# A change to a kernel

A Trainium2 kernel in Tile for eight cores. Each change is traced through the code before it is run; then its result is given, and at the end why.

## The inputs

From the reference program:

~~~python
kernel_name = 'mk_conv_seq_d2_conv_nchw256_b52492'
def setup_float32(seed: int = 0):
    np.random.seed(seed)
    _w = jnp.asarray
    def _rec_inputs():
        import jax
        import jax.numpy as jnp
        _gk = jax.random.key(0)
        x = -0.0005207 + 1.001 * jax.random.normal(jax.random.fold_in(_gk, 1), (2, 256, 64, 64), jnp.float32)
        return x
    x = _rec_inputs()
    def _L0_conv_setup():
        import jax, jax.numpy as jnp
        import numpy as np
        C = 256
        NUM_HEADS = 4
        REDUCTION = 4
        RED = C // REDUCTION
        HEAD_DIM = RED // NUM_HEADS
        SCALE = HEAD_DIM ** (-0.5)
        LN_EPS = 1e-05
        key = jax.random.key(0)
        ks = jax.random.split(key, 9)
        B, H, W = (2, 64, 64)
        x = jax.random.normal(ks[0], (B, C, H, W), dtype=jnp.float32)
        norm_w = jnp.ones((C,), jnp.float32)
        norm_b = jnp.zeros((C,), jnp.float32)
        qkv_w = jax.random.normal(ks[1], (3 * RED, C), jnp.float32) * C ** (-0.5)
        out_w = jax.random.normal(ks[2], (C, RED), jnp.float32) * RED ** (-0.5)
        conv1_w = jax.random.normal(ks[3], (C // 2, C), jnp.float32) * C ** (-0.5)
        conv1_b = jax.random.normal(ks[4], (C // 2,), jnp.float32) * 0.01
        conv2_w = jax.random.normal(ks[5], (1, C // 2), jnp.float32) * (C // 2) ** (-0.5)
        conv2_b = jax.random.normal(ks[6], (1,), jnp.float32) * 0.01
        gamma = jnp.ones((1,), jnp.float32) * 0.5
        return {'x': x, 'norm_w': norm_w, 'norm_b': norm_b, 'qkv_w': qkv_w, 'out_w': out_w, 'conv1_w': conv1_w, 'conv1_b': conv1_b, 'conv2_w': conv2_w, 'conv2_b': conv2_b, 'gamma': gamma}
    _L0_conv_all = _L0_conv_setup()
    _L0_conv_in = {k: v for k, v in _L0_conv_all.items() if k in ('norm_w', 'norm_b', 'qkv_w', 'out_w', 'conv1_w', 'conv1_b', 'conv2_w', 'conv2_b', 'gamma', )}
    del _L0_conv_all
    def _L1_conv_setup():
        import jax, jax.numpy as jnp
        import numpy as np
        HEADS = 4
        key = jax.random.key(0)
        ks = jax.random.split(key, 5)
        return {'x': jax.random.normal(ks[0], (2, 256, 64, 64), dtype=jnp.float32), 'w_qkv': jax.random.normal(ks[1], (768, 256), dtype=jnp.float32) * 0.02, 'b_qkv': jax.random.normal(ks[2], (768,), dtype=jnp.float32) * 0.02, 'w_out': jax.random.normal(ks[3], (256, 256), dtype=jnp.float32) * 0.02, 'b_out': jax.random.normal(ks[4], (256,), dtype=jnp.float32) * 0.02}
    _L1_conv_all = _L1_conv_setup()
    _L1_conv_in = {k: v for k, v in _L1_conv_all.items() if k in ('w_qkv', 'b_qkv', 'w_out', 'b_out', )}
    del _L1_conv_all
    return {
        "x": x,
        "L0_conv_norm_w": _L0_conv_in["norm_w"],
        "L0_conv_norm_b": _L0_conv_in["norm_b"],
        "L0_conv_qkv_w": _L0_conv_in["qkv_w"],
        "L0_conv_out_w": _L0_conv_in["out_w"],
        "L0_conv_conv1_w": _L0_conv_in["conv1_w"],
        "L0_conv_conv1_b": _L0_conv_in["conv1_b"],
        "L0_conv_conv2_w": _L0_conv_in["conv2_w"],
        "L0_conv_conv2_b": _L0_conv_in["conv2_b"],
        "L0_conv_gamma": _L0_conv_in["gamma"],
        "L1_conv_w_qkv": _L1_conv_in["w_qkv"],
        "L1_conv_b_qkv": _L1_conv_in["b_qkv"],
        "L1_conv_w_out": _L1_conv_in["w_out"],
        "L1_conv_b_out": _L1_conv_in["b_out"],
    }
def setup_inputs():
    return {k: jnp.asarray(v).astype(jnp.bfloat16) for k, v in setup_float32(0).items()}
~~~

## The kernel

This version passes the check below. Parts that the changes do not touch are left out, as marked.

~~~python
from concourse import bass, mybir
from concourse.dve_ops import TENSOR_TENSOR_REDUCE
from concourse.masks import make_identity
from concourse.kernels.custom_comms.mesh import tile_mesh_allgather_device
BF = mybir.dt.bfloat16
I32 = mybir.dt.int32
F32 = mybir.dt.float32
ACT = mybir.ActivationFunctionType
ALU = mybir.AluOpType
AX = mybir.AxisListType
GROUPS = [list(range(8))]
K0_NORM2 = 100.0 / 16
Q0_MAX = 7.2
QK1_MAX = 3.0
class InOrder:
    def __init__(self, tc, engine):
        self._tc, self._engine = tc, engine
    def __getattr__(self, name):
        f = getattr(self._engine, name)
        def call(*a, **k):
            return self._tc.keep_in_program_order(f(*a, **k))
        return call
def input_shard_spec():
    return {}
def kernel(tc, ins, outs):
# ... lines 26 to 29 left out
    outr = out.rearrange("b (j p) h w -> b p j (h w)", p=128)
    with tc.sbuf_pool(name="const", bufs=1) as cp:
# ... lines 32 to 35 left out
      ):
# ... lines 37 to 39 left out
        def misc(shape, dt, name):
            return pp.tile(shape, dt, name=name, tag="misc", bufs=2)
        xall = dp.tile([128, 8, 2, 512], BF, name="xall")
        xown = dp.tile([128, 2, 512], BF, name="xown")
        def xch(b, j):
            return xall[:, j, :, :] if b == 0 else xown[:]
        def load_chunk(b, j):
            off = ((pid + j) % 8) * 512 if j else pid * 512
            nc.sync.dma_start(out=xch(b, j), in_=xr[b, :, :, bass.ds(off, 512)])
        wq0 = dp.tile([96, 2, 256], BF, name="wq0")
        nc.scalar.dma_start(out=wq0[:], in_=ins["L0_conv_qkv_w"].rearrange("(t p) c -> p t c", p=96))
        nwb = dp.tile([96, 256], BF, name="nwb")
        nc.scalar.dma_start(out=nwb[:], in_=ins["L0_conv_norm_w"][:].partition_broadcast(96))
        nbb = dp.tile([96, 256], BF, name="nbb")
# ... lines 54 to 57 left out
        ident = cp.tile([128, 128], BF, name="ident")
        make_identity(nc, ident[:])
        onec = cp.tile([128, 1], BF, name="onec")
        dve.memset(onec[:], 1.0)
        mhalf = cp.tile([128, 4], F32, name="mhalf")
        nc.gpsimd.memset(mhalf[:], -0.5)
        zero = dp.tile([128, 512], BF, name="zero")
        dve.memset(zero[:], 0.0)
        def keep_clock(n):
            pw = pp.tile([128, 2, 512], F32, name="s", tag="s", bufs=2)
            for i in range(n):
                pe.matmul(pw[:, i % 2, :], zero[:, 0:128], zero[:], start=True, stop=True)
        keep_clock(9)
        gam = cp.tile([128, 1], BF, name="gam")
        ow0 = dp.tile([128, 2, 64], BF, name="ow0")
        c1 = dp.tile([128, 256], BF, name="c1")
        b1 = cp.tile([128, 1], BF, name="b1")
        w2 = cp.tile([128, 1], BF, name="w2")
        b2 = cp.tile([128, 1], BF, name="b2")
        wqk = dp.tile([128, 3, 2, 256], BF, name="wqk")
        bq1 = cp.tile([128, 3, 2], BF, name="bq1")
        wo = dp.tile([128, 2, 4, 2, 64], BF, name="wo")
        bo = cp.tile([128, 2], BF, name="bo")
        def late_loads():
            ld = nc.sync.dma_start
            ld(out=gam[:], in_=ins["L0_conv_gamma"][:].partition_broadcast(128))
            ld(out=ow0[:], in_=ins["L0_conv_out_w"].rearrange("(t p) r -> p t r", p=128))
# ... lines 85 to 94 left out
            for dup in range(2):
                for t in range(2):
                    ld(out=wo[:, t, :, dup, :], in_=ins["L1_conv_w_out"][128 * t:128 * t + 128, :].rearrange("p (h r) -> p h r", h=4))
            ld(out=bo[:], in_=ins["L1_conv_b_out"].rearrange("(t p) -> p t", p=128))
        w1 = dp.tile([96, 2, 256], F32, name="w1")
        wm = cp.tile([96, 2], F32, name="wm")
        wc = dp.tile([96, 2, 256], BF, name="wc")
        wT = cp.tile([128, 2, 193], BF, name="wT")
        dve.memset(wT[:, :, 128:129], 1.0 / 256)
        kT0 = dp.tile([128, 8, 512], BF, name="kT0")
        v00 = dp.tile([128, 32, 4, 17], BF, name="v00")
        pay0 = dp.tile([128, 784], BF, name="kv1")
        gat0 = dp.tile([128, 8, 784], BF, name="kv1g")
        qT = [dp.tile([128, 3, 512], BF, name=f"qT{b}") for b in range(2)]
        stg = [dp.tile([128, 4, 4, 32], BF, name=f"stg{i}") for i in range(3)]
        qb = [dp.tile([128, 512], BF, name=f"qb{b}") for b in range(2)]
        n2 = dp.tile([128, 36, 4], F32, name="n2")
        lim = dp.tile([128, 7], F32, name="lim")
        met = dp.tile([128, 7], F32, name="met")
        padm = dp.tile([96, 4, 32], BF, name="padm")
        hm4 = dp.tile([128, 4], F32, name="hm4")
        hm = cp.tile([128, 3], F32, name="hm")
        def kdst(b, j):
            return kT0[:, j, :] if b == 0 else pay0[:, 0:512]
        def vdst(b, j):
            return v00[:, 4 * j:4 * j + 4, :, :] if b == 0 else pay0[:, 512:784].rearrange("p (k h d) -> p k h d", k=4, h=4)
        def k_l0(b, mt):
            i, k = divmod(mt, 4)
            return kT0[:, i, 128 * k:128 * k + 128] if b == 0 else gat0[:, i, 128 * k:128 * k + 128]
        def v_l0(b, mt, h):
            i, k = divmod(mt, 4)
            return v00[:, mt, h, :] if b == 0 else gat0[:, i, 512 + 68 * k + 17 * h:512 + 68 * k + 17 * h + 17]
        for i in range(3):
            dve.memset(stg[i][:], 0.0)
        dve.memset(padm[:], 0.0)
        dve.memset(v00[:, :, :, 16:17], 0.25)
        dve.memset(vdst(1, 0)[:, :, :, 16:17], 0.25)
        dve.tensor_reduce(hm4[:], ident[:].rearrange("p (h d) -> p h d", h=4), axis=AX.X, op=ALU.add)
        dve.tensor_copy(hm[:, 1:3], hm4[:].rearrange("p (a e) -> p e a", a=2)[:, 1, :])
        dve.tensor_add(hm[:, 0:1], hm4[:, 0:1], hm4[:, 2:3])
        qlo = cp.tile([128, 3], F32, name="qlo")
        qhi = cp.tile([128, 3], F32, name="qhi")
        dve.tensor_scalar_mul(qlo[:], hm[:], -Q0_MAX)
        dve.tensor_scalar_mul(qhi[:], hm[:], Q0_MAX)
        for t in range(2):
            dve.custom_op(TENSOR_TENSOR_REDUCE, out=w1[:, t, :], in0=wq0[:, t, :], in1=nwb[:], s0=0.0, s1=1.0, accum_out=wm[:, t:t + 1])
        dve.tensor_scalar_mul(wm[:], wm[:], 1.0 / 256)
        for t in range(2):
            dve.tensor_scalar(wc[:, t, :], w1[:, t, :], wm[:, t:t + 1], None, op0=ALU.subtract)
        xsq00 = wp.tile([128, 2, 512], BF, name="xsq", bufs=2)
        act.activation(xsq00[:], xch(0, 0), ACT.Square)
        pt = misc([128, 2, 192], BF, "pt")
        for ct in range(2):
            for t in range(2):
                pe.transpose(pt[:, ct, 96 * t:96 * t + 96], wc[:, t, 128 * ct:128 * ct + 128], ident[:96, :96])
        bcol = dp.tile([96, 2], F32, name="bcol")
        bcolb = dp.tile([96, 2], BF, name="bcolb")
        bqc = cp.tile([128, 1], F32, name="bqc")
        brow = cp.tile([128, 64], F32, name="brow")
        def bias(t):
            dve.custom_op(TENSOR_TENSOR_REDUCE, out=w1[:, t, :], in0=wq0[:, t, :], in1=nbb[:], s0=0.0, s1=1.0, accum_out=bcol[:, t:t + 1])
            dve.tensor_copy(bcolb[:, t:t + 1], bcol[:, t:t + 1])
        bias(0)
        dve.tensor_copy(padm[0:64, :, 0:16], ident[0:64, 0:64].rearrange("p (h d) -> p h d", h=4))
        dve.tensor_copy(wT[:, :, 0:128], pt[:, :, 64:192])
        dve.tensor_copy(wT[:, :, 129:193], pt[:, :, 0:64])
        def bias_q():
            pb = pp.tile([128, 1], F32, name="pbq", tag="acc", bufs=2)
            pe.matmul(pb[:], padm[:].rearrange("p h e -> p (h e)"), bcolb[:, 0:1], start=True, stop=True)
            dve.tensor_copy(bqc[:], pb[:])
        def bias_v():
            bb = dp.tile([96, 128], BF, name="bb")
            dve.tensor_copy(bb[:], bcol[:, 1:2].to_broadcast([96, 128]))
            pb = misc([128, 96], F32, "pb")
            pe.matmul(pb[:], bb[:], ident[:96, :96], start=True, stop=True)
            dve.tensor_copy(brow[:], pb[:, 32:96])
        def squares(xc):
            xsq = wp.tile([128, 2, 512], BF, name="xsq", bufs=2)
            dve.tensor_mul(xsq[:], xc, xc)
            return xsq
        def project(dst, xc, blks, cols):
            for i, blk in enumerate(blks):
                for ct in range(2):
                    pe.matmul(dst[:, i, :], xc[:, ct, 128 * blk:128 * blk + 128], wT[:, ct, cols], start=(ct == 0), stop=(ct == 1))
        def stats(xc, xsq):
            pst = misc([128, 4, 2], F32, "pst")
            for i, src in enumerate((xc, xsq)):
                for blk in range(4):
                    for ct in range(2):
                        pe.matmul(pst[:, blk, i:i + 1], src[:, ct, 128 * blk:128 * blk + 128], wT[:, ct, 128:129], start=(ct == 0), stop=(ct == 1))
            sx = wp.tile([128, 4], F32, name="sx")
            dve.tensor_copy(sx[:], pst[:, :, 0])
            msq = wp.tile([128, 4], F32, name="msq")
            dve.scalar_tensor_tensor(msq[:], sx[:], 16.0, sx[:], op0=ALU.mult, op1=ALU.mult)
            var = wp.tile([128, 4], F32, name="var")
            dve.scalar_tensor_tensor(var[:], pst[:, :, 1], 16.0, msq[:], op0=ALU.mult, op1=ALU.subtract)
            dve.tensor_scalar(var[:], var[:], 0.0, 16e-5, op0=ALU.max, op1=ALU.add)
            rst = wp.tile([128, 4], F32, name="rst", bufs=3)
            nc.gpsimd.tensor_tensor(rst[:], var[:], mhalf[:], op=ALU.pow)
            r2 = wp.tile([128, 4], F32, name="r2", bufs=3)
            nc.gpsimd.tensor_mul(r2[:], rst[:], rst[:])
            return rst, r2
        def scaled(dst, src, rst, lo=0, n=4):
            dve.tensor_mul(dst, src.rearrange("p k (h d) -> p k h d", h=4),
                           rst[:, lo:lo + n].unsqueeze(2).unsqueeze(3).to_broadcast([128, n, 4, 16]))
        def key_norms(pkv, n):
            kc = wp.tile([128, n, 64], BF, name=f"kc{n}", bufs=1)
            dve.tensor_copy(kc[:], pkv[:, :, 0:64])
            sq = wp.tile([128, n, 64], BF, name=f"ksq{n}", bufs=1)
            dve.tensor_mul(sq[:], kc[:], kc[:])
            nraw = wp.tile([128, n, 4], F32, name=f"nraw{n}")
            dve.tensor_reduce(nraw[:], sq[:].rearrange("p k (h d) -> p k h d", h=4), axis=AX.X, op=ALU.add)
            return nraw
        def key_scales(nraw, rst, r2, dst, lo=0, n=4):
            dve.tensor_mul(dst, nraw[:], r2[:, lo:lo + n].unsqueeze(2).to_broadcast([128, n, 4]))
            fk = wp.tile([128, n, 4], F32, name=f"fk{n}")
            dve.scalar_tensor_tensor(fk[:], dst, K0_NORM2, rst[:, lo:lo + n].unsqueeze(2).to_broadcast([128, n, 4]), op0=ALU.is_le, op1=ALU.mult)
            return fk
        def staged_keys(dst, pkv, fk, n=4):
            dve.tensor_mul(dst, pkv[:, :, 0:64].rearrange("p k (h d) -> p k h d", h=4), fk[:].unsqueeze(3).to_broadcast([128, n, 4, 16]))
        def turned(i, tag="misc"):
            pt = pp.tile([128, 512], BF, name="ptk", tag=tag, bufs=2)
            for blk in range(4):
                pe.transpose(pt[:, 128 * blk:128 * blk + 128], stg[i][:, blk, :, :].rearrange("p h d -> p (h d)"), ident[:])
            return pt
        def biased(b, pt):
            dve.tensor_scalar(qb[b][:], pt[:], 4.0, bqc[:, 0:1], op0=ALU.mult, op1=ALU.add)
        def masked(b, e):
            dve.tensor_scalar(qT[b][:, e, :], qb[b][:], qhi[:, e:e + 1], qlo[:, e:e + 1], op0=ALU.min, op1=ALU.max)
        KV = slice(0, 128)
        QC = slice(129, 193)
        def first_chunk():
            xc = xch(0, 0)
            rst, r2 = stats(xc, xsq00)
            pq = pp.tile([128, 4, 64], F32, name="pq0", tag="acc", bufs=2)
            project(pq, xc, range(4), QC)
            pkv = misc([128, 4, 128], F32, "pkv")
            project(pkv, xc, range(4), KV)
            bias_q()
            xsq01 = wp.tile([128, 2, 512], BF, name="xsq", bufs=2)
            act.activation(xsq01[:], xch(0, 1), ACT.Square)
            nraw = key_norms(pkv, 4)
            pend1 = stats(xch(0, 1), xsq01)
            keep_clock(5)
            scaled(stg[0][:, :, :, 0:16], pq[:], rst)
            ptq = turned(0, "acc")
            fk = key_scales(nraw, rst, r2, n2[:, 0:4, :])
            staged_keys(stg[1][:, :, :, 0:16], pkv, fk)
            biased(0, ptq)
            keep_clock(3)
            ptk = turned(1)
            act.copy(kdst(0, 0), ptk[:])
            masked(0, 0)
            masked(0, 1)
            masked(0, 2)
            scaled(vdst(0, 0)[:, :, :, 0:16], pkv[:, :, 64:128], rst)
            return pend1
        def chunk_gen(j, done=None):
            xc = xch(0, j)
            xsq = None if done else squares(xc)
            pkv = misc([128, 4, 128], F32, "pkv")
            project(pkv[:, 0:2, :], xc, (0, 1), KV)
            yield
            project(pkv[:, 2:4, :], xc, (2, 3), KV)
            nraw = key_norms(pkv, 4)
            yield
            rst, r2 = done or stats(xc, xsq)
            yield
            fk = key_scales(nraw, rst, r2, n2[:, 4 * j:4 * j + 4, :])
            staged_keys(stg[1][:, :, :, 0:16], pkv, fk)
            scaled(vdst(0, j)[:, :, :, 0:16], pkv[:, :, 64:128], rst)
            yield
            ptk = turned(1)
            dve.tensor_copy(kdst(0, j), ptk[:])
        def own1_gen():
            xc = xch(1, 0)
            xsq = squares(xc)
            yield
            rst, r2 = stats(xc, xsq)
            yield
            pq = misc([128, 4, 64], F32, "pq0")
            project(pq, xc, range(4), QC)
            scaled(stg[0][:, :, :, 0:16], pq[:], rst)
            yield
            for half in range(2):
                pkv = misc([128, 2, 128], F32, "pkv")
                project(pkv, xc, (2 * half, 2 * half + 1), KV)
                fk = key_scales(key_norms(pkv, 2), rst, r2, n2[:, 32 + 2 * half:34 + 2 * half, :], 2 * half, 2)
                staged_keys(stg[2][:, 2 * half:2 * half + 2, :, 0:16], pkv, fk, 2)
                scaled(vdst(1, 0)[:, 2 * half:2 * half + 2, :, 0:16], pkv[:, :, 64:128], rst, 2 * half, 2)
                yield
            ptk = turned(2)
            dve.tensor_copy(kdst(1, 0), ptk[:])
            yield
            share0()
            yield
            ptq = turned(0)
            biased(1, ptq)
            yield
            for e in range(3):
                masked(1, e)
            yield
        def share0():
            with tc.collective(replica_groups=GROUPS, shared_outs=[gat0[:]], sems=1) as cc:
                (recv,) = cc.sems
                n = cc.remote_dma_broadcast_einops(gat0[:], pay0[:], remote_sem=recv, repeat="R p f -> S p R f")
                cc.wait_inc(recv, n, acquire=[gat0[:]])
        flag = cp.tile([1, 1], I32, name="flag")
        o0 = {}
        acc0 = {}
        def s_l0(b, mt, hp):
            s = pp.tile([128, 2, 512], F32, name="s", tag="s", bufs=2)
            if hp == 0:
                pe.matmul(s[:, 0, 0:192], zero[:, 0:128], zero[:, 0:192], start=True, stop=True)
            for e in range(2):
                r = slice(0, 128) if hp else slice(64 * e, 64 * e + 64)
                pe.matmul(s[:, e, :], k_l0(b, mt)[r, :], qT[b][r, 1 + e if hp else 0, :], start=True, stop=True)
            return s
        def exp_(s, scale):
            p = wp.tile([128, 2, 512], BF, name="p", tag="p", bufs=4)
            act.activation(p[:], s[:], ACT.Exp, scale=scale)
            return p
        def av_l0(b, mt, hp, p):
            if mt == 0 and hp == 0:
                acc0[b] = pp.tile([128, 4, 4, 17], F32, name="acc0", tag="acc", bufs=2)
# ... lines 320 to 325 left out
            if mt == 31 and hp == 1:
                rs = wp.tile([128, 4, 4], F32, name="rs0")
                dve.reciprocal(rs[:], acc[:, :, :, 16])
                on = wp.tile([128, 4, 4, 16], F32, name="on0")
                dve.tensor_mul(on[:], acc[:, :, :, 0:16], rs[:].unsqueeze(3).to_broadcast([128, 4, 4, 16]))
                o0[b] = on
        owT = cp.tile([64, 2, 128], BF, name="owT")
        c1T = cp.tile([128, 2, 128], BF, name="c1T")
        wqT = cp.tile([128, 3, 2, 2, 128], BF, name="wqT")
        woT = cp.tile([128, 4, 2, 128], BF, name="woT")
        bvrow = cp.tile([128, 256], F32, name="bvrow")
        def turn_weights(*jobs):
            for dst, srcs in jobs:
                pt = misc([128, 2, 128], BF, "ptw")
                for k, src in enumerate(srcs):
                    pe.transpose(pt[:, k, :], src, ident[:])
                dve.tensor_copy(dst, pt[:])
                yield
        def weights0():
            dve.tensor_scalar_mul(ow0[:], ow0[:], gam[:, 0:1])
            yield
            pt = misc([64, 2, 128], BF, "pto")
            for t in range(2):
                pe.transpose(pt[:, t, :], ow0[:, t, :], ident[:])
            dve.tensor_copy(owT[:], pt[:])
            yield
            bias(1)
            yield from turn_weights((c1T[:], [c1[:, 128 * t:128 * t + 128] for t in range(2)]))
            bias_v()
        def weights1():
            wf = wqT[:].rearrange("p s q t o -> p (s q t) o")
            yield from turn_weights(*((wf[:, 2 * sq:2 * sq + 2, :], [wqk[:, sq // 2, sq % 2, 128 * t:128 * t + 128] for t in range(2)])
                                      for sq in range(6)))
            bvb = dp.tile([128, 2, 128], BF, name="bvb")
            dve.tensor_copy(bvb[:], bq1[:, 2, :].unsqueeze(2).to_broadcast([128, 2, 128]))
            yield
            pbv = misc([128, 256], F32, "pbv")
            for q in range(2):
                pe.matmul(pbv[:, 128 * q:128 * q + 128], bvb[:, q, :], ident[:], start=True, stop=True)
            dve.tensor_copy(bvrow[:], pbv[:])
        def weights2():
            wof = woT[:].rearrange("p h t c -> p (h t) c")
            yield from turn_weights(*((wof[:, 2 * h:2 * h + 2, :], [wo[:, t, h, :, :].rearrange("p e r -> p (e r)") for t in range(2)])
                                      for h in range(4)))
        dyn = {}
        def dyn_gen(b):
            pd = misc([128, 512], F32, "pd")
            for ct in range(2):
                pe.matmul(pd[:], c1T[:, ct, :], xch(b, 0)[:, ct, :], start=(ct == 0), stop=(ct == 1))
            d1 = wp.tile([128, 512], BF, name="d1", bufs=1)
            dve.tensor_scalar(d1[:], pd[:], b1[:, 0:1], 0.0, op0=ALU.add, op1=ALU.max)
            yield
            pdy = misc([128, 4], F32, "pdy")
            for blk in range(4):
                pe.matmul(pdy[:, blk:blk + 1], d1[:, 128 * blk:128 * blk + 128], w2[:], start=True, stop=True)
            dy = wp.tile([128, 4], F32, name="dy")
            dve.tensor_scalar(dy[:], pdy[:], b2[:, 0:1], None, op0=ALU.add)
            dyn[b] = dy
        x1 = [dp.tile([128, 2, 512], BF, name=f"x1{b}") for b in range(2)]
        q1 = [dp.tile([128, 2, 512], BF, name=f"q1{b}") for b in range(2)]
        pay = [dp.tile([128, 2064], BF, name=f"pay{b}") for b in range(2)]
        qs = [dp.tile([128, 8, 2, 8, 8], BF, name=f"qs{b}") for b in range(2)]
        qr = [dp.tile([128, 8, 2, 8, 8], BF, name=f"qr{b}") for b in range(2)]
        gat = [dp.tile([128, 8, 2064], BF, name=f"gat{b}") for b in range(2)]
        def l1_init(b):
            nc.gpsimd.memset(pay[b][:, 1024:2064].rearrange("p (k h d) -> p k h d", k=4, h=4)[:, :, :, 64:65], 1.0)
        def l0_out(b):
            ob = wp.tile([128, 4, 64], BF, name="ob")
            on = o0[b][:].rearrange("p k h d -> p k (h d)")
            dve.tensor_add(on, on, brow[:].unsqueeze(1).to_broadcast([128, 4, 64]))
            dve.tensor_mul(ob[:], on, dyn[b][:].unsqueeze(2).to_broadcast([128, 4, 64]))
            yield
            pt = misc([64, 512], BF, "pto0")
            for blk in range(4):
                pe.transpose(pt[:, 128 * blk:128 * blk + 128], ob[:, blk, :], ident[:])
            oT = wp.tile([64, 512], BF, name="oT0")
            dve.tensor_copy(oT[:], pt[:])
            yield
            for t in range(2):
                px = misc([128, 512], F32, "px")
                pe.matmul(px[:], owT[:, t, :], oT[:], start=True, stop=False)
                pe.matmul(px[:], ident[:], xch(b, 0)[:, t, :], start=False, stop=True)
                yield
                th = wp.tile([128, 512], F32, name="th", bufs=1)
                act.activation(th[:], px[:], ACT.Tanh, scale=0.5)
                dve.tensor_scalar(x1[b][:, t, :], th[:], 0.5, 0.5, op0=ALU.mult, op1=ALU.add)
                yield
        def l1_proj(b):
            for q in range(2):
                pk = misc([128, 512], F32, "pk")
                for ct in range(2):
                    pe.matmul(pk[:], wqT[:, 1, q, ct, :], x1[b][:, ct, :], start=(ct == 0), stop=(ct == 1))
                    if ct == 0:
                        yield
                dve.tensor_scalar(pay[b][:, 512 * q:512 * q + 512], pk[:], QK1_MAX, -QK1_MAX, op0=ALU.min, op1=ALU.max)
                yield
            wv = wqT[:, 2]
            pv4 = pay[b][:, 1024:2064].rearrange("p (k h d) -> p k h d", k=4, h=4)
            for k2 in range(2):
                pv = misc([128, 2, 256], F32, "pv")
                for kk in range(2):
                    blk = 2 * k2 + kk
                    for ct in range(2):
                        pe.matmul(pv[:, kk, :].rearrange("p (q o) -> p q o", q=2), x1[b][:, ct, 128 * blk:128 * blk + 128],
                                         wv[:, :, ct, :], start=(ct == 0), stop=(ct == 1))
                dve.tensor_add(pv4[:, 2 * k2:2 * k2 + 2, :, 0:64], pv[:].rearrange("p k (h d) -> p k h d", h=4),
                                     bvrow[:].rearrange("p (h d) -> p h d", h=4).unsqueeze(1).to_broadcast([128, 2, 4, 64]))
                yield
            for q in range(2):
                pq = misc([128, 512], F32, "pq")
                for ct in range(2):
                    pe.matmul(pq[:], wqT[:, 0, q, ct, :], x1[b][:, ct, :], start=(ct == 0), stop=(ct == 1))
                    if ct == 0:
                        yield
                dve.tensor_scalar(qs[b][:, :, q, :, :].rearrange("p S i o -> p o S i"),
                                        pq[:].rearrange("p (o S i) -> p o S i", o=8, S=8), bq1[:, 0, q:q + 1], QK1_MAX, op0=ALU.add, op1=ALU.min)
                dve.tensor_scalar(qs[b][:, :, q, :, :], qs[b][:, :, q, :, :], -QK1_MAX, None, op0=ALU.max)
                yield
            with tc.collective(replica_groups=GROUPS, shared_outs=[gat[b][:], qr[b][:]], sems=1) as cc:
                (recv,) = cc.sems
                i1 = cc.remote_dma_broadcast_einops(gat[b][:], pay[b][:], remote_sem=recv, repeat="R p f -> S p R f")
                i2 = cc.remote_dma_broadcast_einops(qr[b][:].rearrange("p R q i o -> p R (q i o)"), qs[b][:].rearrange("p S q i o -> p S (q i o)"),
                                                    remote_sem=recv, rearrange="R p S f -> S p R f")
                cc.wait_inc(recv, i1 + i2, acquire=[gat[b][:], qr[b][:]])
        def l1_recv(b):
            for q in range(2):
                dve.tensor_copy(q1[b][:, q, :].rearrange("p (i R o) -> p i R o", i=8, R=8),
                                      qr[b][:, :, q, :, :].rearrange("p R i o -> p i R o"))
        acc1 = {}
        ob1 = {}
        def s_l1(b, nb, m2):
            s = pp.tile([128, 2, 2, 2, 128], F32, name="s", tag="s", bufs=2)
            for q in range(2):
                for m in range(2):
                    r, blk = divmod(2 * m2 + m, 4)
                    for e in range(2):
                        w = slice(64 * e, 64 * e + 64)
                        pe.matmul(s[:, e, q, m, :], gat[b][w, r, 512 * q + 128 * blk:512 * q + 128 * blk + 128],
                                  q1[b][w, q, 128 * nb:128 * nb + 128], start=True, stop=True)
            return s
        def av_l1(b, nb, m2, p):
            if m2 == 0:
                acc1[b, nb] = pp.tile([128, 4, 65], F32, name="acc1", tag="acc", bufs=2)
            acc = acc1[b, nb]
            for m in range(2):
                r, blk = divmod(2 * m2 + m, 4)
# ... lines 472 to 477 left out
                                  start=(m2 == 0 and m == 0 and h == 0), stop=(m2 == 15 and m == 1), skip_group_check=True)
            if m2 == 15:
                rs = wp.tile([128, 4], F32, name="rs1")
                dve.reciprocal(rs[:], acc[:, :, 64])
                ob1[b, nb] = wp.tile([128, 4, 64], BF, name="ob1", bufs=2)
                dve.tensor_mul(ob1[b, nb][:], acc[:, :, 0:64], rs[:].unsqueeze(2).to_broadcast([128, 4, 64]))
        def l1_out(b, nb):
            ob = ob1[b, nb]
            last = (b, nb) == (1, 1)
            W = 257 if last else 256
            y = wp.tile([128, W], BF, name="ylast" if last else "y", bufs=1 if last else 2)
            yv = y[:, 0:256].rearrange("p (t n) -> p t n", t=2)
            for e in range(2):
                w = slice(64 * e, 64 * e + 64)
                py = misc([128, 2, 64], F32, "py")
                for t in range(2):
                    for h in range(4):
                        pe.matmul(py[:, t, :], woT[w, h, t, :], ob[w, h, :], start=(h == 0), stop=(h == 3))
                if last and e == 0:
                    bad = wp.tile([128, 7], F32, name="bad", bufs=1)
                    dve.tensor_tensor(bad[:], met[:], lim[:], op=ALU.is_ge)
                    dve.tensor_reduce(y[:, 256:257], bad[:], axis=AX.X, op=ALU.max)
                for t in range(2):
                    dve.scalar_tensor_tensor(yv[:, t, w], py[:, t, :], bo[:, t:t + 1], x1[b][:, t, 128 * nb + 64 * e:128 * nb + 64 * e + 64],
                                             op0=ALU.add, op1=ALU.add)
                yield
            yg = wp.tile([128, 8, W], BF, name="yglast" if last else "yg", bufs=1 if last else 2)
            tile_mesh_allgather_device(tc, yg[:], y[:], "R p f -> S p R f", replica_groups=GROUPS)
            for t in range(2):
                nc.sync.dma_start(out=outr[b, :, t, :].rearrange("p (r n) -> p r n", r=8)[:, :, 128 * nb:128 * nb + 128],
                                  in_=yg[:, :, 128 * t:128 * t + 128])
            if last:
                yield
                pf = misc([1, 8], F32, "pf")
                pe.matmul(pf[:], onec[:], yg[:, :, 256:257].rearrange("p r o -> p (r o)"), start=True, stop=True)
                nbad = wp.tile([1, 1], F32, name="nbad")
                dve.tensor_reduce(nbad[:], pf[:], axis=AX.X, op=ALU.add)
                dve.tensor_copy(flag[:], nbad[:])
        def checks(cols):
            for c in cols:
                src = {0: n2[:].rearrange("p k h -> p (k h)"), 1: qb[0][:], 2: qb[1][:], 3: pay[0][:, 0:1024], 4: pay[1][:, 0:1024],
                       5: qs[0][:].rearrange("p S q i o -> p (S q i o)"), 6: qs[1][:].rearrange("p S q i o -> p (S q i o)")}[c]
                dve.tensor_reduce(met[:, c:c + 1], src, axis=AX.X, op=ALU.max, apply_absolute_value=True)
                dve.memset(lim[:, c:c + 1], K0_NORM2 if c == 0 else Q0_MAX if c < 3 else QK1_MAX)
                yield
        groups = []
        for b in range(2):
            for mt in range(32):
                for hp in range(2):
                    groups.append((lambda b=b, mt=mt, hp=hp: s_l0(b, mt, hp), lambda p, b=b, mt=mt, hp=hp: av_l0(b, mt, hp, p), 1.0))
        for b in range(2):
            for nb in range(4):
                for m2 in range(16):
                    groups.append((lambda b=b, nb=nb, m2=m2: s_l1(b, nb, m2), lambda p, b=b, nb=nb, m2=m2: av_l1(b, nb, m2, p), 0.125))
        fill = {}
        def at(g, f):
            fill.setdefault(g, []).append(f)
        def spread(g, gen, steps=(1,)):
            def piece(g, i):
                def f():
                    if next(gen, at) is not at:
                        n = g + steps[min(i, len(steps) - 1)]
                        fill.setdefault(n, []).append(piece(n, i + 1))
                return f
            at(g, piece(g, 0))
        def chain(*gens):
            for gen in gens:
                yield from gen
                yield
        at(0, late_loads)
        pend1 = first_chunk()
        chunk1 = chunk_gen(1, pend1)
        spread(0, chunk1, (1, 2, 1))
        for j in range(2, 8):
            spread(8 * j - 14, chunk_gen(j), (2, 2, 3, 2))
        spread(6, own1_gen(), (2, 8, 8, 8, 5, 1, 10, 1))
        spread(21, chain(weights0(), dyn_gen(0)), (2, 6, 2, 14, 2, 6))
        spread(63, weights1(), (1,))
        spread(105, weights2(), (3,))
        spread(84, chain(dyn_gen(1)))
        for b in range(2):
            at(60 + 64 * b, lambda b=b: l1_init(b))
            spread(70 + 64 * b, chain(l0_out(b), l1_proj(b)), (2,))
        spread(115, checks((0, 1, 2, 3, 5)), (4,))
        spread(200, checks((4, 6)), (4,))
        at(118, lambda: l1_recv(0))
        at(184, lambda: l1_recv(1))
        for b in range(2):
            for nb in range(4):
                if (b, nb) != (1, 3):
                    spread(129 + 64 * b + 16 * (nb + 1), (lambda b, nb: (yield from l1_out(b, nb)))(b, nb), (1, 1, 20) if (b, nb) == (1, 1) else (1,))
        N = len(groups)
        ss = {g: groups[g][0]() for g in range(2)}
        next(chunk1)
        for g in range(N):
            p = exp_(ss.pop(g), groups[g][2])
# ... lines 574 to 581 left out
      with tc.If(unsafe > 0):
# ... lines 583 to 586 left out
        ):
            pe, dve, act = nc.tensor, nc.vector, nc.scalar
            stg = [dp.tile([128, 4, 4, 32], BF, name=f"stgs{i}") for i in range(2)]
            for i in range(2):
                dve.memset(stg[i][:], 0.0)
            for b in range(2):
                xs = dp.tile([128, 2, 4096], BF, name="xs")
                nc.sync.dma_start(out=xs[:], in_=xr[b])
                x1s = dp.tile([128, 2, 4096], BF, name="x1s")
                qa = dp.tile([128, 3, 4096], BF, name="qa")
                ka = dp.tile([128, 4096], BF, name="ka")
                va = dp.tile([128, 32, 4, 17], BF, name="va")
                dya = dp.tile([128, 32], F32, name="dya")
                dve.memset(va[:, :, :, 16:17], 0.25)
                qT[b] = qa
                def attend(acc, h, scores, scale, values):
                    S = wp.tile([128, 4096], F32, name="S", bufs=1)
                    for i in range(8):
                        ps = pp.tile([128, 512], F32, name="fs", tag="fs", bufs=2)
                        scores(ps, i)
                        dve.tensor_copy(S[:, 512 * i:512 * i + 512], ps[:])
                    mx = wp.tile([128, 1], F32, name="mx")
                    dve.tensor_reduce(mx[:], S[:], axis=AX.X, op=ALU.max)
                    dve.tensor_scalar_mul(mx[:], mx[:], -scale)
                    P = wp.tile([128, 4096], BF, name="P", bufs=1)
                    act.activation(P[:], S[:], ACT.Exp, scale=scale, bias=mx[:, 0:1])
                    for i in range(8):
                        pt = pp.tile([128, 4, 128], BF, name="ft", tag="ft", bufs=2)
                        for k in range(4):
                            m = 4 * i + k
                            pe.transpose(pt[:, k, :], P[:, 128 * m:128 * m + 128], ident[:])
                        PT = wp.tile([128, 4, 128], BF, name="PT")
                        dve.tensor_copy(PT[:], pt[:])
# ... lines 620 to 622 left out
                for j in range(8):
                    xc = xs[:, :, 512 * j:512 * j + 512]
                    rst, _ = stats(xc, squares(xc))
                    pq = misc([128, 4, 64], F32, "pq0")
                    project(pq, xc, range(4), QC)
                    scaled(stg[0][:, :, :, 0:16], pq[:], rst)
                    ptq = turned(0)
                    qf = wp.tile([128, 512], F32, name="qf")
                    dve.tensor_scalar(qf[:], ptq[:], 4.0, bqc[:, 0:1], op0=ALU.mult, op1=ALU.add)
                    for e in range(3):
                        dve.tensor_scalar_mul(qa[:, e, 512 * j:512 * j + 512], qf[:], hm[:, e:e + 1])
                    pkv = misc([128, 4, 128], F32, "pkv")
                    project(pkv, xc, range(4), KV)
                    scaled(stg[1][:, :, :, 0:16], pkv[:, :, 0:64], rst)
                    scaled(va[:, 4 * j:4 * j + 4, :, 0:16], pkv[:, :, 64:128], rst)
                    ptk = turned(1)
                    dve.tensor_copy(ka[:, 512 * j:512 * j + 512], ptk[:])
                    pd = misc([128, 512], F32, "pd")
                    for ct in range(2):
                        pe.matmul(pd[:], c1T[:, ct, :], xc[:, ct, :], start=(ct == 0), stop=(ct == 1))
                    d1 = wp.tile([128, 512], BF, name="d1", bufs=1)
# ... lines 644 to 648 left out
                with tc.For_i(0, 32, 1) as i:
                    qt = wp.tile([128, 3, 128], BF, name="qt")
                    dve.tensor_copy(qt[:], qa[:, :, bass.ds(i * 128, 128)])
                    xt = wp.tile([128, 2, 128], BF, name="xt")
                    dve.tensor_copy(xt[:], xs[:, :, bass.ds(i * 128, 128)])
                    dy = wp.tile([128, 1], F32, name="dy1")
                    dve.tensor_copy(dy[:], dya[:, bass.ds(i, 1)])
                    acc = pp.tile([128, 4, 17], F32, name="accs", tag="acc", bufs=1)
                    for h in range(4):
                        w, e = {0: (slice(0, 64), 0), 2: (slice(64, 128), 0), 1: (slice(0, 128), 1), 3: (slice(0, 128), 2)}[h]
                        def scores(ps, m):
                            pe.matmul(ps[:], qt[w, e, :], ka[w, 512 * m:512 * m + 512], start=True, stop=True)
                        attend(acc, h, scores, 1.0, lambda m, h: va[:, m, h, :])
                    rs = wp.tile([128, 4], F32, name="rss")
                    dve.reciprocal(rs[:], acc[:, :, 16])
                    on = wp.tile([128, 4, 16], F32, name="ons")
# ... lines 665 to 667 left out
                    ob = wp.tile([128, 64], BF, name="obs")
# ... lines 669 to 671 left out
                    oT = wp.tile([64, 128], BF, name="oTs")
# ... lines 673 to 677 left out
                    th = wp.tile([128, 2, 128], F32, name="ths")
                    act.activation(th[:], px[:], ACT.Tanh, scale=0.5)
                    dve.tensor_scalar(x1s[:, :, bass.ds(i * 128, 128)], th[:], 0.5, 0.5, op0=ALU.mult, op1=ALU.add)
                q1s = dp.tile([128, 2, 4096], BF, name="q1s")
                k1s = dp.tile([128, 2, 4096], BF, name="k1s")
                v1s = dp.tile([128, 32, 4, 65], BF, name="v1s")
# ... lines 684 to 705 left out
                with tc.For_i(0, 32, 1) as i:
                    qt = wp.tile([128, 2, 128], BF, name="qt1")
                    dve.tensor_copy(qt[:], q1s[:, :, bass.ds(i * 128, 128)])
                    xt = wp.tile([128, 2, 128], BF, name="xt1")
                    dve.tensor_copy(xt[:], x1s[:, :, bass.ds(i * 128, 128)])
                    acc = pp.tile([128, 4, 65], F32, name="accs1", tag="acc", bufs=1)
                    for h in range(4):
                        q, w = h // 2, slice(64 * (h % 2), 64 * (h % 2) + 64)
                        def scores(ps, m):
                            pe.matmul(ps[:], qt[w, q, :], k1s[w, q, 512 * m:512 * m + 512], start=True, stop=True)
                        attend(acc, h, scores, 0.125, lambda m, h: v1s[:, m, h, :])
                    rs = wp.tile([128, 4], F32, name="rss1")
                    dve.reciprocal(rs[:], acc[:, :, 64])
                    ob = wp.tile([128, 4, 64], BF, name="obs1")
                    dve.tensor_mul(ob[:], acc[:, :, 0:64], rs[:].unsqueeze(2).to_broadcast([128, 4, 64]))
                    y = wp.tile([128, 2, 128], BF, name="ys")
# ... lines 722 to 731 left out
~~~

## The check

Each version is built for the chip and then run in the instruction-level simulator with its race detector on. The run must end, and the outputs must be finite and agree with the reference within bounds. A version can fail by a data race, a semaphore race, a deadlock, NaN or inf, wrong values, a read of memory that it has not written, or a refusal by the build. The simulator fills memory that was never written with NaN and refuses most reads of bytes that still belong to an earlier tile. Tile gives a tile its slot at its first write; tiles of one tag take their slots in the order in which the code first writes them, while other ready work may be reordered; a deadlock over slots is found when the kernel is built.

## Change 1, to the kernel above

~~~diff
--- before.py
+++ after.py
@@ -142,7 +142,8 @@
         for t in range(2):
             dve.tensor_scalar(wc[:, t, :], w1[:, t, :], wm[:, t:t + 1], None, op0=ALU.subtract)
         xsq00 = wp.tile([128, 2, 512], BF, name="xsq", bufs=2)
-        act.activation(xsq00[:], xch(0, 0), ACT.Square)
+        act.activation(xsq00[:, 0, :], xch(0, 0)[:, 0, :], ACT.Square)
+        dve.tensor_mul(xsq00[:, 1, :], xch(0, 0)[:, 1, :], xch(0, 0)[:, 1, :])
         pt = misc([128, 2, 192], BF, "pt")
         for ct in range(2):
             for t in range(2):
@@ -154,11 +155,11 @@
         def bias(t):
             dve.custom_op(TENSOR_TENSOR_REDUCE, out=w1[:, t, :], in0=wq0[:, t, :], in1=nbb[:], s0=0.0, s1=1.0, accum_out=bcol[:, t:t + 1])
             dve.tensor_copy(bcolb[:, t:t + 1], bcol[:, t:t + 1])
-        bias(0)
-        dve.tensor_copy(padm[0:64, :, 0:16], ident[0:64, 0:64].rearrange("p (h d) -> p h d", h=4))
         dve.tensor_copy(wT[:, :, 0:128], pt[:, :, 64:192])
         dve.tensor_copy(wT[:, :, 129:193], pt[:, :, 0:64])
         def bias_q():
+            bias(0)
+            dve.tensor_copy(padm[0:64, :, 0:16], ident[0:64, 0:64].rearrange("p (h d) -> p h d", h=4))
             pb = pp.tile([128, 1], F32, name="pbq", tag="acc", bufs=2)
             pe.matmul(pb[:], padm[:].rearrange("p h e -> p (h e)"), bcolb[:, 0:1], start=True, stop=True)
             dve.tensor_copy(bqc[:], pb[:])
@@ -205,8 +206,10 @@
             nraw = wp.tile([128, n, 4], F32, name=f"nraw{n}")
             dve.tensor_reduce(nraw[:], sq[:].rearrange("p k (h d) -> p k h d", h=4), axis=AX.X, op=ALU.add)
             return nraw
-        def key_scales(nraw, rst, r2, dst, lo=0, n=4):
+        def key_scales(nraw, rst, r2, dst, lo=0, n=4, between=None):
             dve.tensor_mul(dst, nraw[:], r2[:, lo:lo + n].unsqueeze(2).to_broadcast([128, n, 4]))
+            if between:
+                between()
             fk = wp.tile([128, n, 4], F32, name=f"fk{n}")
             dve.scalar_tensor_tensor(fk[:], dst, K0_NORM2, rst[:, lo:lo + n].unsqueeze(2).to_broadcast([128, n, 4]), op0=ALU.is_le, op1=ALU.mult)
             return fk
@@ -234,24 +237,25 @@
             xsq01 = wp.tile([128, 2, 512], BF, name="xsq", bufs=2)
             act.activation(xsq01[:], xch(0, 1), ACT.Square)
             nraw = key_norms(pkv, 4)
-            pend1 = stats(xch(0, 1), xsq01)
-            keep_clock(5)
-            scaled(stg[0][:, :, :, 0:16], pq[:], rst)
+            keep_clock(7)
+            fk = key_scales(nraw, rst, r2, n2[:, 0:4, :], between=lambda: scaled(stg[0][:, :, :, 0:16], pq[:], rst))
             ptq = turned(0, "acc")
-            fk = key_scales(nraw, rst, r2, n2[:, 0:4, :])
             staged_keys(stg[1][:, :, :, 0:16], pkv, fk)
             biased(0, ptq)
-            keep_clock(3)
+            keep_clock(1)
             ptk = turned(1)
             act.copy(kdst(0, 0), ptk[:])
             masked(0, 0)
             masked(0, 1)
             masked(0, 2)
             scaled(vdst(0, 0)[:, :, :, 0:16], pkv[:, :, 64:128], rst)
-            return pend1
+            return xsq01
         def chunk_gen(j, done=None):
             xc = xch(0, j)
-            xsq = None if done else squares(xc)
+            if done:
+                done = done()
+            else:
+                xsq = squares(xc)
             pkv = misc([128, 4, 128], F32, "pkv")
             project(pkv[:, 0:2, :], xc, (0, 1), KV)
             yield
@@ -372,6 +376,8 @@
             pd = misc([128, 512], F32, "pd")
             for ct in range(2):
                 pe.matmul(pd[:], c1T[:, ct, :], xch(b, 0)[:, ct, :], start=(ct == 0), stop=(ct == 1))
+                if ct == 0:
+                    yield
             d1 = wp.tile([128, 512], BF, name="d1", bufs=1)
             dve.tensor_scalar(d1[:], pd[:], b1[:, 0:1], 0.0, op0=ALU.add, op1=ALU.max)
             yield
@@ -404,6 +410,7 @@
             for t in range(2):
                 px = misc([128, 512], F32, "px")
                 pe.matmul(px[:], owT[:, t, :], oT[:], start=True, stop=False)
+                yield
                 pe.matmul(px[:], ident[:], xch(b, 0)[:, t, :], start=False, stop=True)
                 yield
                 th = wp.tile([128, 512], F32, name="th", bufs=1)
@@ -425,6 +432,8 @@
                 pv = misc([128, 2, 256], F32, "pv")
                 for kk in range(2):
                     blk = 2 * k2 + kk
+                    if kk:
+                        yield
                     for ct in range(2):
                         pe.matmul(pv[:, kk, :].rearrange("p (q o) -> p q o", q=2), x1[b][:, ct, 128 * blk:128 * blk + 128],
                                          wv[:, :, ct, :], start=(ct == 0), stop=(ct == 1))
@@ -481,12 +490,18 @@
                 dve.reciprocal(rs[:], acc[:, :, 64])
                 ob1[b, nb] = wp.tile([128, 4, 64], BF, name="ob1", bufs=2)
                 dve.tensor_mul(ob1[b, nb][:], acc[:, :, 0:64], rs[:].unsqueeze(2).to_broadcast([128, 4, 64]))
+        residual = {}
+        def l1_residual(b, nb):
+            residual[b, nb] = xb = wp.tile([128, 2, 128], F32, name="xb", bufs=2)
+            for t in range(2):
+                dve.tensor_scalar(xb[:, t, :], x1[b][:, t, 128 * nb:128 * nb + 128], bo[:, t:t + 1], None, op0=ALU.add)
         def l1_out(b, nb):
             ob = ob1[b, nb]
             last = (b, nb) == (1, 1)
             W = 257 if last else 256
             y = wp.tile([128, W], BF, name="ylast" if last else "y", bufs=1 if last else 2)
             yv = y[:, 0:256].rearrange("p (t n) -> p t n", t=2)
+            xb = residual.pop((b, nb))
             for e in range(2):
                 w = slice(64 * e, 64 * e + 64)
                 py = misc([128, 2, 64], F32, "py")
@@ -497,14 +512,12 @@
                     bad = wp.tile([128, 7], F32, name="bad", bufs=1)
                     dve.tensor_tensor(bad[:], met[:], lim[:], op=ALU.is_ge)
                     dve.tensor_reduce(y[:, 256:257], bad[:], axis=AX.X, op=ALU.max)
-                for t in range(2):
-                    dve.scalar_tensor_tensor(yv[:, t, w], py[:, t, :], bo[:, t:t + 1], x1[b][:, t, 128 * nb + 64 * e:128 * nb + 64 * e + 64],
-                                             op0=ALU.add, op1=ALU.add)
+                dve.tensor_add(yv[:, :, w], py[:], xb[:, :, w])
                 yield
             yg = wp.tile([128, 8, W], BF, name="yglast" if last else "yg", bufs=1 if last else 2)
             tile_mesh_allgather_device(tc, yg[:], y[:], "R p f -> S p R f", replica_groups=GROUPS)
             for t in range(2):
-                nc.sync.dma_start(out=outr[b, :, t, :].rearrange("p (r n) -> p r n", r=8)[:, :, 128 * nb:128 * nb + 128],
+                (nc.scalar if (b, nb, t) == (1, 3, 1) else nc.sync).dma_start(out=outr[b, :, t, :].rearrange("p (r n) -> p r n", r=8)[:, :, 128 * nb:128 * nb + 128],
                                   in_=yg[:, :, 128 * t:128 * t + 128])
             if last:
                 yield
@@ -545,25 +558,26 @@
                 yield from gen
                 yield
         at(0, late_loads)
-        pend1 = first_chunk()
-        chunk1 = chunk_gen(1, pend1)
+        xsq01 = first_chunk()
+        chunk1 = chunk_gen(1, lambda: stats(xch(0, 1), xsq01))
         spread(0, chunk1, (1, 2, 1))
         for j in range(2, 8):
             spread(8 * j - 14, chunk_gen(j), (2, 2, 3, 2))
         spread(6, own1_gen(), (2, 8, 8, 8, 5, 1, 10, 1))
-        spread(21, chain(weights0(), dyn_gen(0)), (2, 6, 2, 14, 2, 6))
+        spread(21, chain(weights0(), dyn_gen(0)), (2, 6, 2, 24, 2))
         spread(63, weights1(), (1,))
         spread(105, weights2(), (3,))
         spread(84, chain(dyn_gen(1)))
         for b in range(2):
             at(60 + 64 * b, lambda b=b: l1_init(b))
-            spread(70 + 64 * b, chain(l0_out(b), l1_proj(b)), (2,))
+            spread(66 + 64 * b, chain(l0_out(b), l1_proj(b)), (2,))
         spread(115, checks((0, 1, 2, 3, 5)), (4,))
         spread(200, checks((4, 6)), (4,))
-        at(118, lambda: l1_recv(0))
-        at(184, lambda: l1_recv(1))
+        at(121, lambda: l1_recv(0))
+        at(186, lambda: l1_recv(1))
         for b in range(2):
             for nb in range(4):
+                at(118 + 64 * b + 16 * (nb + 1), lambda b=b, nb=nb: l1_residual(b, nb))
                 if (b, nb) != (1, 3):
                     spread(129 + 64 * b + 16 * (nb + 1), (lambda b, nb: (yield from l1_out(b, nb)))(b, nb), (1, 1, 20) if (b, nb) == (1, 1) else (1,))
         N = len(groups)
~~~

### Trace

1. The hunks in order.
 - `xsq00`: half 0 by ScalarE, half 1 by VectorE.
 - `bias(0)` and the `padm` copy move into `bias_q`.
 - `key_scales` gains `between`.
 - `first_chunk`: chunk 1's `stats` (tag "misc") moves to the first step of `chunk_gen(1)`; `keep_clock` counts change.
 - New yields inside `pd` (`dyn_gen`), `px` (`l0_out`) and `pv` (`l1_proj`), all tag "misc" with two slots.
 - New `residual` and `xb` (F32, two slots), and one `tensor_add` per `e` in `l1_out`.
 - The last store's t=1 half goes to `nc.scalar`.
 - Group numbers in `spread` and `at` change.

2. `xsq00`. Both halves are written before `stats(xc, xsq00)` reads `src[:, ct, ...]` for ct 0 and 1. Input `xch(0, 0)[:, 1, :]` is SBUF bf16, in quadrant 0 for both operands. Tile orders both writers against the matmuls, so all 512 columns of each half are defined.

3. `bias(0)`. Does anything read `bcolb[:, 0:1]`, `padm` or `bqc` before the new place? `bias_q` itself is the only printed reader of `padm` and `bcolb`, and `bias(0)` now stands just above that matmul. `biased(0, ptq)` reads `bqc` later. `w1` is overwritten by `bias(0)` after both `wc` subtractions on the same engine, and `padm` had its zero memset earlier. Nothing is left unwritten.

4. First chunk slots. "acc" order is `pq0`, `pbq`, `ptq`. `ptq` needs one free slot: `pbq` is released by `tensor_copy(bqc[:], pb[:])`, and `pq0` by `scaled`, which runs as `between` ahead of `turned(0, "acc")`. "misc" order is `pst`, `pkv`, `ptk`, then in `next(chunk1)` the second `pst` and `pkv`. The first `pkv` ends with the `scaled(vdst(0, 0)...)` and `ptk` with `act.copy`, both written before. No slot is awaited from later code.

5. `done`. `done = done()` yields the tuple `(rst, r2)`, so `done or stats(xc, xsq)` never reaches the unset `xsq`. With `None`, `xsq = squares(xc)` is set. The late lambda binds `xsq01` after `first_chunk` returned it. "xsq" slots: `xsq00`, `xsq01`, then chunk 2 at g=2; `xsq00` was consumed in `first_chunk`. Chunk 1's steps run before the loop and at g=0, 1, 3 and 4, so `kT0[:, 1]` precedes group 8. `rst` has three slots: chunk 0, chunk 1, chunk 2 (g=6), own (g=8, taking chunk 0's); all earlier users are written by then.

6. `weights0` and `dyn_gen(0)` with steps (2, 6, 2, 24, 2): 21 scale, 23 `owT`, 29 `c1T`, 31 `bias_v`, 55 `pd` ct=0, 57 ct=1 and `d1`, 59 `dyn[0]`. `l0_out(0)` starts at 66, so `dyn[0]` and `brow` exist. Between 55 and 57 nothing else takes "misc": chunk 7 ended at 51, and own1 at 50.

7. Is `o0[0]` set by 66? The loop lines 574 to 581 are left out. The unchanged `l1_out(0, 0)` at 145 reads `ob1`, which comes from group 143, so a distance of 2 serves there. Group 63 to 66 is a distance of 3, and 127 to 130 likewise.

8. Chain b=0, steps of 2: 66 `ob`, 68 `pto0`, 70 and 72 `px`, 74 tanh, 76 and 78 `px`, 80 tanh, 82 end, 84 and 86 `pk`, 88 and 90 `pk`, 92 and 94 `pv`, 96 and 98 `pv`, 100 and 102 `pq`, 104 and 106 `pq`, 108 collective. `weights1` runs 63 to 70: `wqT` is complete at 68 and `bvrow` at 70, ahead of 84 and 94. `l1_recv(0)` at 121 follows 108 and precedes group 128.

9. Can two "misc" tiles stay open while a third must come first on PE? At 70, `px` opens and `pbv` takes the other slot, whose `pto0`/`ptw` users are all written; `pbv` closes at once. At 84, `fill[84]` holds `dyn_gen(1)` first, then the chain: `pd` and `pk` are both open. At 85 `pd` gets ct=1 and is read by `d1`. At 86 the chain's piece was queued at 84 and the other at 85, so `pk` closes first, then `pdy` opens. No third tile arrives in between. `weights2` at 105 meets `pq` held from 104 to 106: one `ptw`, other slot.

10. Chain b=1 from 130: `px` 134 to 144, `pk` 148 to 154, `pv` 156 to 162, `pq` 164 to 170, collective 172. `l1_out(0, nb)` uses `py` at 145, 146, 161, 162, 177, 178, 193 and 194. At 161 `pv` is open and `py` takes the other slot. At 162 the chain's piece was queued at 160 and `l1_out`'s at 161, so `pv` finishes before the second `py`. The collective stays between the gathers at 163 and 179. `l1_recv(1)` at 186 precedes group 192.

11. Accumulation across the yields. The Trainium skill's PSUM page says a `first_mm` clears bits over the whole bank and the written quadrants, without clearing data. Tiles are padded to a bank, so an interleaved matmul into another tile leaves `pd` and `px` alone. In `pv`, kk=0 has finished its ct=1 matmul before kk=1 starts, so clearing its bits costs nothing.

12. `xb`. Written at 134, 150, 166, 182, 198, 214, 230, 246; popped at 145, 161, 177, 193, 209, 225, 241, and for (1, 3) in the omitted tail, after 246. Each is consumed before the next but one is written, so two slots suffice. `x1[0]` is complete at 80 and `x1[1]` at 144. `xb[:, :, w]`, `py` and `yv[:, :, w]` are all [128, 2, 64]. The same page allows a VectorE instruction one PSUM tensor input; `py` is the only one here. Sums equal the former (py + bo) + x1 up to rounding. Growth is 2 KiB per partition, which is small.

13. The scalar-queue store reads `yg[:, :, 128:256]` and writes `outr[1, :, 1]` columns that the sync store does not touch. It is a plain copy, legal from that queue, and Tile supplies its wait on the gather.

14. Weighing. The riskiest new access is the `px`/`pd`/`pv` tile kept open over a yield with two "misc" slots; the order within `fill[86]` and `fill[162]`, made by the `fill.setdefault(n, []).append` in `piece`, closes it. The omitted loop lines leave a small remainder. The forecast is that the version passes.

Verdict before the run: it passes the check (chance of passing: 88 in 100).

### Result

The version passed the check.

## Why change 1 passed

A near version deadlocked:

~~~text
concourse.bass_interp.DeadlockException: Deadlock detected!
Tile pst_1438 (needed by I-1439, InstMatmult from kernel.py::21) is waiting for a slot of tag 'misc' of pool 'ps' (bufs=2); all of that tag's slots are held by pd_1422, pkv_1361.
If the tiles on a line above must be live at the same time, raise bufs= for their tag or give some of them another tag.
Core 0, ins I-1440, InstMatmult from kernel.py::21 deadlocked waiting for instruction I-1439, InstMatmult from kernel.py::21 to start in instruction I-1440
Core 0, ins I-1441, InstMatmult from kernel.py::21 deadlocked waiting for instruction I-1440, InstMatmult from kernel.py::21 to start in instruction I-1441
[cut]
~~~

From that version to this one:

~~~diff
--- before.py
+++ after.py
@@ -565,5 +565,5 @@
             spread(8 * j - 14, chunk_gen(j), (2, 2, 3, 2))
         spread(6, own1_gen(), (2, 8, 8, 8, 5, 1, 10, 1))
-        spread(21, chain(weights0(), dyn_gen(0)), (2, 6, 2, 14, 2, 6))
+        spread(21, chain(weights0(), dyn_gen(0)), (2, 6, 2, 24, 2))
         spread(63, weights1(), (1,))
         spread(105, weights2(), (3,))
~~~

The easiest break was the new `yield` inside `dyn_gen`: it keeps `pd`, a "misc" tile, open between its two matmuls, and "misc" has `bufs=2`. The rule comes from the message: a first write waits until a slot of its tag is free.

In the near version the steps `(2, 6, 2, 14, 2, 6)` run pieces at 21, 23, 29, 31, 45, 47 and 53, so `pd` opens at 45 and closes at 47. Chunk 7 starts at 8*7 - 14 = 42: `pkv` at 42 and 44, `stats` at 46, the last read of `pkv` at 49. So `pst` at 46 finds both slots taken. The message says this: `pst_1438` waits, slots "held by pd_1422, pkv_1361". By this schedule that `pkv` is likely chunk 7's. It needs `rst` from `pst` before its release, and `pd`'s second matmul is issued after `pst`'s; the message shows each matmul waiting for the previous one to start.

The passing line `(2, 6, 2, 24, 2)` moves `pd` to 55 and 57, after chunk 7 ends at 51 and `own1_gen` at 50. `dyn[0]` follows at 59, still before `l0_out(0)` at 66.

On a chip. No chip run of this version is shown, and a pass in the simulator leaves that open.

The trace in hindsight. Step 6 decided it: it counted `pd` at 55 and 57 and found chunk 7 and own1 finished, the very overlap the near version's run shows.

Step 14 is false in "the order within `fill[86]` and `fill[162]` ... closes it". Either order holds at most two "misc" tiles: `pd` is read at 85, the first `py` at 161, and `pdy` and the second `py` are each read in their own step. For `dyn_gen(0)` the closing line is the tuple with 24.

Step 7 and the tail in step 12 rested on left-out loop lines; the pass settles them for the simulator.

To carry over. When a yield is put between two matmuls of one PSUM tile, list every tile of that tag alive from its first write to its last read, over all interleaved generators, and compare the count with `bufs`.
